# Forward pass of a graph neural network with edge features

A Trainium2 kernel in raw Bass, and a series of changes to it. Each change is traced through the code, then its result is given.

The kernel runs a graph network in phases, and `barrier` makes every engine drain and wait for the other four between phases. Within a phase each engine follows its own instruction stream over tiles of 512 rows, and semaphores whose counts grow with the step number order the engines. `run_steps` writes out the first and last steps and runs the others in a `Fori` loop, two steps an iteration, so that the buffer index `k.b` is a plain number. In the third phase the sync engine loads and stores tiles, the tensor engine does the matmuls and transposes, the scalar engine activates the loaded `p3h` tiles and moves and activates PSUM banks, and the vector and gpsimd engines do the adds and layer norms. The working buffers of a phase are cut from one `arena` by `take`; in the third phase most of those reused across engines have two halves indexed by `k.b`.

## The inputs

The reference program's inputs, by name, type and shape:

~~~text
x: float32 [50000, 256]
src: int32 [25000]
dst: int32 [25000]
edge_attr_256: float32 [25000, 256]
edge_attr_64: float32 [25000, 64]
L0_gnn_W1: float32 [256, 256]
L0_gnn_b1: float32 [256]
L0_gnn_gamma: float32 [256]
L0_gnn_beta: float32 [256]
L0_gnn_W2: float32 [256, 256]
L0_gnn_b2: float32 [256]
L0_gnn_eps: float32 [1]
L1_gnn_u: float32 [64, 128]
L1_gnn_W1: float32 [448, 512]
L1_gnn_b1: float32 [512]
L1_gnn_W2: float32 [512, 256]
L1_gnn_b2: float32 [256]
L2_gnn_W: float32 [256, 256]
L2_gnn_attn_l: float32 [8, 32]
L2_gnn_attn_r: float32 [8, 32]
L3_gnn_W: float32 [256, 256]
L3_gnn_att_src: float32 [4, 64]
L3_gnn_att_dst: float32 [4, 64]
L3_gnn_bias: float32 [256]
~~~

## The kernel

This version passes the check below. Parts that the changes do not touch are left out, as marked.

~~~python
import concourse.bass as bass
from concourse import mybir
from contextlib import ExitStack
class Step:
    def __init__(self, s, b, n):
        self.s, self.b, self.n = s, b, n
    def plus(self, d):
        t = self.b + d
        return Step(self.s + d, t % 2, self.n + t // 2)
    def known(self):
        return isinstance(self.s, int)
def run_steps(eng, total, body, start=0, peel=2, tail=2):
    first, last = (start + peel + 1) // 2, (start + total - tail) // 2
    for s in range(start, 2 * first):
        body(Step(s, s % 2, s // 2))
    with eng.Fori(first, last) as n:
        body(Step(2 * n, 0, n))
        body(Step(2 * n + 1, 1, n))
    for s in range(2 * last, start + total):
        body(Step(s, s % 2, s // 2))
def at(s):
    return Step(s, s % 2, s // 2)
class Beat:
    def __init__(self, s, i, m, period):
        self.s, self.i, self.m, self.period = s, i, m, period
    def plus(self, d):
        t = self.i + d
        return Beat(self.s + d, t % self.period, self.m + t // self.period, self.period)
    def known(self):
        return isinstance(self.s, int)
    def slot(self, n):
        return self.i % n
    def turn(self, n):
        return self.m * (self.period // n) + self.i // n
def beat(s, period):
    return Beat(s, s % period, s // period, period)
def run_beats(eng, total, body, period, peel=4, tail=4, start=0):
    first, last = -(-(start + peel) // period), (start + total - tail) // period
    for s in range(start, period * first):
# ... lines 40 to 43 left out
    for s in range(period * last, start + total):
        body(beat(s, period))
def wait(eng, sem, value):
    if not isinstance(value, int) or value > 0:
        eng.wait_ge(sem, value)
def gnn_program(nc, x, src, dst, ea256, ea64,
                w1_0, b1_0, gamma_0, beta_0, w2_0, b2_0, eps_0,
# ... lines 51 to 53 left out
    ALU = mybir.AluOpType
    ACT = mybir.ActivationFunctionType
    AXX = mybir.AxisListType.X
    P = 128
    N, D = x.shape
    E, DE = ea64.shape
    HID = w1_1.shape[1]
    H2, H3 = al_2.shape[0], as_3.shape[0]
    FH = D // P
    KH = HID // P
    J = 4
    STEP = P * J
    BIG = 1.0e30
    LN_EPS = 1e-5
    SLOPE = 0.2
    NS = -(-N // STEP)
    NLAST = (N - (NS - 1) * STEP) // J
    ES = -(-E // STEP)
    ELAST = (E - (ES - 1) * STEP) // J
    assert (NS - 1) * STEP + NLAST * J == N and (ES - 1) * STEP + ELAST * J == E
    C = J * (-(-E // (P * J)))
    EFULL = E // C
    EREM = E - EFULL * C
    CS = C // J
    assert EFULL == P - 1 and EREM > 1
    TROWS = 3 * P * (-(-(N + J * P + 1) // (3 * P)))
    TW0 = D + DE + 4
    AW = 16
    TW = D + AW
    SC, MC = D, D + AW // 2
    tab0 = nc.dram_tensor("tab0", [TROWS, TW0], F32).ap()
    tab = nc.dram_tensor("tab", [N, TW], F32).ap()
    h1_d = nc.dram_tensor("h1_d", [NS, P, FH, STEP], F32).ap()
    x2_d = nc.dram_tensor("x2_d", [N, D], F32).ap()
    x3_d = nc.dram_tensor("x3_d", [N, D], F32).ap()
    def node_view(t, k, cols=slice(None), start=0):
        if k.known() and k.s - start == NS - 1:
            a = t[(NS - 1) * STEP:N, cols].rearrange("(p j) d -> p j d", j=J)
            return a, NLAST
        a = t[0:(NS - 1) * STEP, cols].rearrange("(s p j) d -> s p j d", p=P, j=J)
        return a[k.s - start, :, :, :], P
    def live(k, total):
        return not (k.known() and k.s >= total)
    ctx = ExitStack()
    with ctx:
        def sb(name, shape, dt=F32):
            return ctx.enter_context(nc.sbuf_tensor(name, shape, dt))
        def sem(name):
            return ctx.enter_context(nc.semaphore(name))
# ... lines 103 to 131 left out
        IDX = sb("IDX", [P, 3, C], I32)
        NEG = sb("NEG", [P, C])
        CT = sb("CT", [P, P])
        fixg = sb("fixg", [P, 1], I32)
        fixs = sb("fixs", [P, 1], I32)
        ARENA = 32 * 1024
        arena = sb("arena", [P, ARENA])
        cursor = [0]
        def take(shape, dt=F32, parts=P):
            n = 1
            for d in shape:
                n *= d
            n += n % 2
            a = arena[0:parts, cursor[0]:cursor[0] + n]
            cursor[0] += n
            assert cursor[0] <= ARENA, cursor[0]
            if dt != F32:
                a = a.bitcast(dt)
            if len(shape) > 1:
                names = "abcd"[:len(shape)]
                pat = " ".join(names)
                m = 1
                for d in shape:
                    m *= d
                a = a[:, 0:m].rearrange(f"p ({pat}) -> p {pat}", **{c: d for c, d in zip(names, shape)})
            return a
        def fresh():
            cursor[0] = 0
        psum = ctx.enter_context(nc.psum_tensor("psum", [P, 8, 512], F32))
# ... lines 161 to 166 left out
        PHASES = []
        def barrier(eng, k):
            eng.drain().then_inc(s_phase, 1)
            eng.wait_ge(s_phase, 5 * k)
        fresh()
        srcI = take([ES, J], I32)
        dstI = take([ES, J], I32)
        NX, NC = 4, 8
# ... lines 175 to 199 left out
        PADROW = N + J * P
        NFILL = TROWS // (3 * P)
        def p1_sync(sp):
            sp.wait_ge(q["pad"], 2)
            for I, a in ((srcI, src), (dstI, dst)):
                sp.dma_start(I[:, 0:ES - 1, :], a[0:(ES - 1) * STEP].rearrange("(s p j) -> p s j", p=P, j=J)).then_inc(q["idx"], 16)
                sp.dma_start(I[0:ELAST, ES - 1, :], a[(ES - 1) * STEP:E].rearrange("(p j) -> p j", j=J)).then_inc(q["idx"], 16)
            sp.wait_ge(s_c["id"], 1)
            t0 = tab0.rearrange("(k p r) c -> k p (r c)", p=P, r=3)
            with sp.Fori(0, NFILL) as i:
                sp.dma_start(t0[i, :, :], zero[:, :]).then_inc(s_c["fill0"], 16)
        def p1_act_loads(act):
            loads = [(W1a[:, :, :], w1_0.rearrange("(f p) d -> p f d", p=P)),
                     (W2a[:, :, :], w2_0.rearrange("(f p) d -> p f d", p=P)),
                     (W1b[:, :, :], w1_1[0:D, :].rearrange("(f p) d -> p f d", p=P)),
                     (W1e[0:DE, :], w1_1[D:D + DE, :]),
                     (W1u[:, :], w1_1[D + DE:D + DE + P, :]),
                     (W2b[:, :, :], w2_1.rearrange("(f p) d -> p f d", p=P)),
                     (Wg[2][:, :, 0:D], w_2.rearrange("(f p) d -> p f d", p=P)),
                     (lda, w_3.rearrange("(f p) d -> p f d", p=P)),
                     (b2a[:, :], b2_0.rearrange("(a d) -> a d", a=1).to_broadcast([P, D])),
                     (b2b[:, :], b2_1.rearrange("(a d) -> a d", a=1).to_broadcast([P, D])),
                     (bias3[:, :], bias_3.rearrange("(a d) -> a d", a=1).to_broadcast([P, D])),
                     (onepe[:, :], eps_0.rearrange("(a d) -> a d", a=1).to_broadcast([P, 1])),
                     (u0[:, :], u_1[0, :].rearrange("(p a) -> p a", a=1))]
            for i, v in enumerate((b1_0, gamma_0, beta_0)):
                for f in range(FH):
                    loads.append((colv[:, i, f:f + 1], v[f * P:(f + 1) * P].rearrange("(p a) -> p a", a=1)))
            for k in range(KH):
# ... lines 229 to 232 left out
            loads += [(dI[0:EFULL, :], dst[0:EFULL * C].rearrange("(p c) -> p c", c=C)),
# ... lines 234 to 237 left out
                      (sS[EFULL:P, 0:EREM], src[EFULL * C:E].rearrange("(a c) -> a c", a=1))]
            act.wait_ge(q["pad"], 5)
            with nc.allow_non_contiguous_dma(reason="a weight vector a partition each, once"):
                for o, i in loads:
# ... lines 242 to 246 left out
        def p1_scalar(act):
            def load(k):
                b = k.slot(NX)
                wait(act, q["csum"], J * (k.s - NX + 1))
                if k.known() and k.s == ES - 1:
                    act.dma_start(eat[0:ELAST, b, :, :], ea256[(ES - 1) * STEP:E, :].rearrange("(p j) d -> p j d", j=J)).then_inc(e1_ea[b], 16)
                    act.dma_start(msg[0:ELAST, b, :, D:D + DE], ea64[(ES - 1) * STEP:E, :].rearrange("(p j) d -> p j d", j=J)).then_inc(e1_ea[b], 16)
                else:
                    act.dma_start(eat[:, b, :, :], ea_v[k.s, :, :, :]).then_inc(e1_ea[b], 16)
                    act.dma_start(msg[:, b, :, D:D + DE], ef_v[k.s, :, :, :]).then_inc(e1_ea[b], 16)
            act.wait_ge(q["ones"], 2)
            for s in range(NX - 1):
                load(beat(s, NC))
            nloads[0] = p1_act_loads(act)
            def body(k):
                if live(k.plus(NX - 1), ES):
                    load(k.plus(NX - 1))
                for j in range(J):
                    act.wait_ge(q["csum"], J * k.s + j + 1)
                    if j == 0:
                        wait(act, q["scat"], 16 * J * (k.s - NC + 1))
                    act.activation(comb[:, k.slot(NC), j, :], psum[:, 2 + j, 0:TW0], ACT.Copy).then_inc(q["comb"], 1)
# ... lines 269 to 278 left out
        def p1_gpsimd(pool):
            pool.memset(srcI[:, ES - 1, :], PADROW).then_inc(q["pad"], 1)
            pool.memset(dstI[:, ES - 1, :], 0).then_inc(q["pad"], 1)
            pool.memset(dI, N).then_inc(q["pad"], 1)
            pool.memset(dnI, N).then_inc(q["pad"], 1)
            pool.memset(sS, 0).then_inc(q["pad"], 1)
            pool.memset(zero[:, :], 0.0).then_inc(s_c["id"], 1)
            pool.memset(blank[:, :, 0:MC], 0.0).then_inc(s_c["blank"], 1)
            pool.memset(blank[:, :, MC:TW], -BIG).then_inc(s_c["blank"], 1)
            pool.memset(hold[:, :], 0.0).then_inc(q["pad"], 1)
            pool.wait_ge(q["pad"], 6)
            pool.memset(ident[:, :], 0.0).then_inc(s_c["id"], 1)
            pool.memset(early[:, :], 1.0).then_inc(s_c["id"], 1)
            pool.wait_ge(s_c["id"], 3)
# ... lines 293 to 296 left out
            pool.iota(trash4[:, :], pattern=[[P, J]], base=N, channel_multiplier=1,
                      allow_small_or_imprecise_dtypes=True).then_inc(s_c["id"], 1)
            pool.memset(expo[:, :], -0.5).then_inc(s_c["id"], 1)
            pool.memset(lneps[:, :], LN_EPS).then_inc(s_c["id"], 1)
# ... lines 301 to 322 left out
        def p1_vector(v):
# ... lines 324 to 326 left out
            v.wait_ge(q["idx"], 64)
            def first(k):
                wait(v, q["srow"], k.s - 1)
                wait(v, q["same"], J * (k.s - 1))
                v.tensor_scalar(srcF[:, k.slot(2), :], srcI[:, k.s, :], 0.0, None, ALU.add).then_inc(q["srcF"], 1)
            first(beat(0, NC))
            def body(k):
                b = k.slot(2)
                if live(k.plus(1), ES):
                    first(k.plus(1))
                v.wait_ge(q["srow"], k.s + 1)
                wait(v, q["csum"], J * (k.s - 1))
                for j in range(J):
                    v.tensor_scalar(same[:, b, j, :], psum[:, b, :], srcF[:, b, j:j + 1], None,
                                    ALU.is_equal).then_inc(q["same"], 1)
                wait(v, q["d"], k.s)
                v.tensor_tensor(out=far, in0=srcF[:, b, :], in1=trash4[:, :], op=ALU.subtract).then_inc(q["far"], 1)
                for j in range(J):
                    v.wait_ge(q["same"], J * k.s + j + 1)
                    v.tensor_tensor_reduce(out=junk[j], in0=same[:, b, j, 0:(j + 1) * P], in1=early[:, (J - 1 - j) * P:J * P], scale=1.0, scalar=0.0,
                                           op0=ALU.mult, op1=ALU.add, accum_out=cnt[:, j:j + 1]).then_inc(q["cnt"], 1)
                v.wait_ge(q["cnt"], J * (k.s + 1))
                v.wait_ge(q["far"], k.s + 1)
                v.scalar_tensor_tensor(out=fsd, in0=cnt, scalar=0.5, in1=far, op0=ALU.is_lt, op1=ALU.mult).then_inc(q["d"], 1)
                v.wait_ge(q["d"], k.s + 1)
                wait(v, q["scat"], 16 * J * (k.s - NC + 1))
                v.tensor_tensor(out=sidx[:, k.slot(NC), :], in0=fsd, in1=trash4[:, :], op=ALU.add).then_inc(q["sidx"], 1)
                v.wait_ge(e1_xg[k.slot(NX)], 16 * J * (k.turn(NX) + 1))
                v.wait_ge(e1_ea[k.slot(NX)], 32 * (k.turn(NX) + 1))
                v.tensor_tensor(out=msg[:, k.slot(NX), :, 0:D], in0=xg[:, k.slot(NX), :, :], in1=eat[:, k.slot(NX), :, :], op=ALU.mult).then_inc(q["msg"], 1)
            run_beats(v, ES, body, NC, peel=NC)
            v.wait_ge(s_c["w"], nloads[0])
# ... lines 359 to 395 left out
        def p1_tensor(pe):
# ... lines 397 to 406 left out
            def body(k):
                if live(k.plus(1), ES):
                    rows(k.plus(1))
                pe.wait_ge(q["msg"], k.s + 1)
                for j in range(J):
                    wait(pe, q["comb"], J * (k.s - 1) + j + 1)
                    for i in range(j, J):
                        last = pe.matmul(psum[:, 2 + j, 0:TW0], same[:, k.slot(2), i, j * P:(j + 1) * P], msg[:, k.slot(NX), i, :],
                                         start=(i == j), stop=(i == J - 1))
                    last.then_inc(q["csum"], 1)
# ... lines 417 to 423 left out
            for k in range(KH):
                pe.matmul(psum[:, 6, k:k + 1], W1u[:, k * P:(k + 1) * P], u0[:, :], start=True, stop=True).then_inc(q["wt"], 1)
            pe.wait_ge(s_c["prep"], 3)
            pe.matmul(psum[:, 7, 0:P], dF[:, C - 1:C].to_broadcast([P, P]), ident[:, :], start=True, stop=True).then_inc(q["row"], 1)
        fresh()
        p2x = take([4, J, D])
# ... lines 430 to 437 left out
        NB = 4
# ... lines 439 to 441 left out
        USES = [(NS + NB - 1 - b) // NB for b in range(NB)]
        def p2_sync(sp):
            r = p2
            def store(k):
                sp.wait_ge(r["h1"], FH * (k.s + 1))
                sp.dma_start(h1_d[k.s, :, :, :], h1[:, k.slot(4), :, :]).then_inc(n_w[k.slot(4)], 16)
            def body(k):
                b = k.slot(4)
                wait(sp, r["h"], k.s - 3)
                a, n = node_view(x, k)
                sp.dma_start(p2x[0:n, b, :, :], a).then_inc(n_x[b], 16)
                a, n = node_view(tab0, k, slice(0, D))
                sp.dma_start(p2a[0:n, b, :, :], a).then_inc(n_t[b], 16)
                if not (k.known() and k.s < 5):
                    store(k.plus(-5))
# ... lines 457 to 461 left out
        def p2_vector(v):
            r = p2
            def h(k):
                b = k.slot(4)
                v.wait_ge(n_x[b], 16 * (k.turn(4) + 1))
                v.wait_ge(n_t[b], 16 * (k.turn(4) + 1))
                wait(v, r["tr"], k.s - 1)
                v.scalar_tensor_tensor(out=p2h[:, k.slot(2), :, :], in0=p2x[:, b, :, :], scalar=onepe[:, 0:1], in1=p2a[:, b, :, :],
                                       op0=ALU.mult, op1=ALU.add).then_inc(r["h"], 1)
            h(beat(0, 4))
            h(beat(1, 4))
            def body(k):
                if live(k.plus(2), NS):
                    h(k.plus(2))
                for g in range(FH):
                    v.wait_ge(r["h1"], FH * k.s + g + 1)
                    a = h1[:, k.slot(4), g, :]
                    if k.known() and k.s == NS - 1:
                        a = a.rearrange("p (j q) -> p j q", j=J)[:, :, 0:NLAST]
                    v.wait_ge(s_c["id"], 8)
                    v.bn_stats(st[:, g, k.s, :], a).then_inc(r["st"], 1)
# ... lines 483 to 488 left out
            v.wait_ge(r["sq"], 1)
            v.tensor_tensor(out=bnA[:, :], in0=tA[:, :, 0], in1=colv[:, 1, :], op=ALU.mult).then_inc(r["fin"], 1)
            v.wait_ge(r["fin"], FH + 2)
            v.tensor_tensor(out=bnB[:, :], in0=mvb[:, :, 0], in1=bnA[:, :], op=ALU.mult).then_inc(r["fin"], 1)
            v.wait_ge(r["fin"], FH + 3)
            v.tensor_tensor(out=bnB[:, :], in0=colv[:, 2, :], in1=bnB[:, :], op=ALU.subtract).then_inc(r["fin"], 1)
# ... lines 495 to 497 left out
        def p2_scalar(act):
            r = p2
            def evac(k):
                b = k.slot(2)
                act.wait_ge(r["tr"], k.s + 1)
                wait(act, r["mm"], FH * (k.s - 1))
                for f in range(FH):
                    act.activation(hT[:, b, f, :], psum[:, 2 * b + f, :], ACT.Copy).then_inc(r["hT"], 1)
            evac(beat(0, 4))
            def body(k):
                if live(k.plus(1), NS):
                    evac(k.plus(1))
                wait(act, n_w[k.slot(4)], 16 * k.turn(4))
                wait(act, r["st"], FH * (k.s - 3))
                for g in range(FH):
                    act.wait_ge(r["mm"], FH * k.s + g + 1)
                    act.activation(h1[:, k.slot(4), g, :], psum[:, 4 + 2 * k.slot(2) + g, :], ACT.Identity, bias=colv[:, 0, g:g + 1]).then_inc(r["h1"], 1)
            run_beats(act, NS, body, 4)
        def p2_tensor(pe):
            r = p2
            def tr(k):
                b = k.slot(2)
                pe.wait_ge(r["h"], k.s + 1)
                wait(pe, r["hT"], FH * (k.s - 1))
                for f in range(FH):
                    for j in range(J):
                        last = pe.transpose(psum[:, 2 * b + f, j * P:(j + 1) * P], p2h[:, b, j, f * P:(f + 1) * P], ident[:, :])
                last.then_inc(r["tr"], 1)
            tr(beat(0, 4))
            def body(k):
                b = k.slot(2)
                if live(k.plus(1), NS):
                    tr(k.plus(1))
                pe.wait_ge(r["hT"], FH * (k.s + 1))
                wait(pe, r["h1"], FH * (k.s - 1))
                for g in range(FH):
                    for f in range(FH):
                        last = pe.matmul(psum[:, 4 + 2 * b + g, :], W1a[:, f, g * P:(g + 1) * P], hT[:, b, f, :],
                                         start=(f == 0), stop=(f == FH - 1))
                    last.then_inc(r["mm"], 1)
            run_beats(pe, NS, body, 4)
        def linker(eng, sm, k, per_step):
            c = [0]
            def link(ins):
                c[0] += 1
                assert c[0] <= per_step
                ins.then_inc(sm, 1)
                eng.wait_ge(sm, k.s * per_step + c[0])
            return link
        class Norm:
# ... lines 548 to 554 left out
            def stats(self, v, k, r):
                for j in range(J):
                    v.bn_stats(self.st[:, j, :], r[:, j, :]).then_inc(self.s["st"], 1)
                wait(v, self.s["ve"], k.s)
                v.wait_ge(self.s["st"], J * (k.s + 1))
                v.memset(self.hold, 0.0)
                for j in range(J):
                    v.bn_aggr(self.mv[:, j, :], self.st[:, j, :]).then_inc(self.s["mv"], 1)
# ... lines 563 to 566 left out
                pool.wait_ge(self.s["ve"], k.s + 1)
                pool.tensor_tensor(out=self.rs, in0=self.ve, in1=expo[:, :], op=ALU.pow).then_inc(self.s["rs"], 1)
            def scale(self, v, k, r, y):
                v.wait_ge(self.s["rs"], k.s + 1)
                for j in range(J):
                    v.tensor_scalar(y[:, j, :], r[:, j, :], self.mv[:, j, 0:1], self.rs[:, j:j + 1],
                                    ALU.subtract, ALU.mult).then_inc(self.s["y"], 1)
        fresh()
        p3h = take([2, FH, STEP])
        p3y = take([FH, STEP])
        p3x = take([2, J, D])
        p3e = take([2, J, DE + 4])
        em = take([2, J, 2, DE])
        rc = take([J])
        rA = take([J, D])
        x1 = take([2, J, D])
        x1b = take([2, J, D])
        x1T = take([FH, STEP])
        eT = take([STEP])
        hid = take([KH, STEP])
        x2 = take([2, J, D])
        lnA = Norm({k: sem(f"lnA_{k}") for k in ("st", "mv", "ve", "rs", "y")})
        lnB = Norm({k: sem(f"lnB_{k}") for k in ("st", "mv", "ve", "rs", "y")})
        p3 = {k: sem(f"p3_{k}") for k in ("y", "xb", "mmA", "rA", "mx", "rc", "em", "tr", "T", "hidw", "hidr",
                                          "x1b", "mmB", "rB", "pad")}
        p3_h = [sem(f"p3_h{b}") for b in range(2)]
        p3_x = [sem(f"p3_x{b}") for b in range(2)]
        p3_e = [sem(f"p3_e{b}") for b in range(2)]
        p3_w = [sem(f"p3_w{b}") for b in range(2)]
        p3_fill = sem("p3_fill")
        BA, BT, BR, BB = 0, 2, 3, 6
        RING = 3
        def outA(j):
            return psum[:, BA + j // 2, (j % 2) * D:(j % 2 + 1) * D]
        def outB(j):
            return psum[:, BB + j // 2, (j % 2) * D:(j % 2 + 1) * D]
        def p3_sync(sp):
            sp.wait_ge(s_c["blank"], 2)
            def store(k):
                sp.wait_ge(lnB.s["y"], J * (k.s + 1))
                a, n = node_view(x2_d, k)
                sp.dma_start(a, x2[0:n, k.b, :, :]).then_inc(p3_w[k.b], 16)
            def body(k):
                wait(sp, p3["y"], FH * (k.s - 1))
                sp.dma_start(p3h[:, k.b, :, :], h1_d[k.s, :, :, :]).then_inc(p3_h[k.b], 16)
                wait(sp, p3["rA"], 2 * (k.s - 1))
                a, n = node_view(x, k)
                sp.dma_start(p3x[0:n, k.b, :, :], a).then_inc(p3_x[k.b], 16)
                wait(sp, p3["em"], k.s - 1)
                a, n = node_view(tab0, k, slice(D, TW0))
                sp.dma_start(p3e[0:n, k.b, :, :], a).then_inc(p3_e[k.b], 16)
                a, n = node_view(tab, k)
                sp.dma_start(a, blank[0:n, :, :]).then_inc(p3_fill, 16)
                if not (k.known() and k.s < 4):
                    store(k.plus(-4))
            run_steps(sp, NS, body, peel=4)
            for s in range(NS - 4, NS):
                store(Step(s, s % 2, s // 2))
            for b in range(2):
                sp.wait_ge(p3_w[b], 16 * ((NS + 1 - b) // 2))
            sp.wait_ge(p3_fill, 16 * NS)
        def p3_gpsimd(pool):
            def xb(k):
                pool.wait_ge(p3_x[k.b], 16 * (k.n + 1))
                pool.tensor_tensor(out=p3x[:, k.b, :, :], in0=p3x[:, k.b, :, :],
                                   in1=b2a[:, :].rearrange("p (a d) -> p a d", a=1).to_broadcast([P, J, D]), op=ALU.add).then_inc(p3["xb"], 1)
            def x1_b(k):
                pool.wait_ge(lnA.s["y"], J * (k.s + 1))
                wait(pool, lnB.s["y"], J * (k.s - 1))
                pool.tensor_tensor(out=x1b[:, k.b, :, :], in0=x1[:, k.b, :, :],
                                   in1=b2b[:, :].rearrange("p (a d) -> p a d", a=1).to_broadcast([P, J, D]), op=ALU.add).then_inc(p3["x1b"], 1)
            for s in range(2):
                xb(at(s))
                lnA.rstd(pool, at(s))
                x1_b(at(s))
            xb(at(2))
            def body(k):
                if live(k.plus(2), NS):
                    lnA.rstd(pool, k.plus(2))
                lnB.rstd(pool, k)
                if live(k.plus(3), NS):
                    xb(k.plus(3))
                if live(k.plus(2), NS):
                    x1_b(k.plus(2))
            run_steps(pool, NS, body, tail=3)
        def p3_scalar(act):
            def y(k):
                act.wait_ge(p3_h[k.b], 16 * (k.n + 1))
                wait(act, p3["mmA"], J * k.s)
                for f in range(FH):
                    act.activation(p3y[:, f, :], p3h[:, k.b, f, :], ACT.Relu, bias=bnB[:, f:f + 1], scale=bnA[:, f:f + 1]).then_inc(p3["y"], 1)
            def evac(k):
                for f in range(FH):
                    act.wait_ge(p3["tr"], (FH + 1) * k.s + f + 1)
                    act.activation(x1T[:, f, :], psum[:, BT, :], ACT.Copy).then_inc(p3["T"], 1)
                act.wait_ge(p3["tr"], (FH + 1) * (k.s + 1))
                act.activation(eT, psum[:, BT, :], ACT.Copy).then_inc(p3["T"], 1)
            def relu(k):
                wait(act, p3["mmB"], J * k.s)
                for c in range(KH):
                    act.wait_ge(p3["hidw"], KH * k.s + c + 1)
                    act.activation(hid[:, c, :], psum[:, BR + c % RING, :], ACT.Relu, bias=hbias[:, c:c + 1]).then_inc(p3["hidr"], 1)
            y(at(0))
            y(at(1))
            evac(at(0))
            y(at(2))
            def body(k):
                relu(k)
                if live(k.plus(1), NS):
                    evac(k.plus(1))
                if live(k.plus(3), NS):
                    y(k.plus(3))
            run_steps(act, NS, body, tail=3)
        def p3_vector(v):
            def first(k):
                v.wait_ge(p3_e[k.b], 16 * (k.n + 1))
                v.tensor_scalar(rc, p3e[:, k.b, :, DE], 1.0, None, ALU.max).then_inc(p3["mx"], 1)
                v.wait_ge(p3["mx"], k.s + 1)
                v.reciprocal(rc, rc).then_inc(p3["rc"], 1)
                v.wait_ge(p3["rc"], k.s + 1)
                wait(v, p3["tr"], (FH + 1) * (k.s - 1))
                v.tensor_tensor(out=em[:, k.b, :, 0, :], in0=p3e[:, k.b, :, 0:DE],
                                in1=rc.rearrange("p (j a) -> p j a", a=1).to_broadcast([P, J, DE]), op=ALU.mult).then_inc(p3["em"], 1)
                v.wait_ge(p3["xb"], k.s + 1)
                for i in range(2):
                    v.wait_ge(p3["mmA"], J * k.s + 2 * i + 2)
                    v.tensor_tensor(out=rA[:, 2 * i:2 * i + 2, :], in0=psum[:, BA + i, :].rearrange("p (j d) -> p j d", j=2),
                                    in1=p3x[:, k.b, 2 * i:2 * i + 2, :], op=ALU.add).then_inc(p3["rA"], 1)
                v.wait_ge(p3["rA"], 2 * (k.s + 1))
                lnA.stats(v, k, rA)
                wait(v, p3["x1b"], k.s - 1)
                wait(v, p3["tr"], (FH + 1) * (k.s - 1))
                lnA.scale(v, k, rA, x1[:, k.b, :, :])
            def second(k):
                v.wait_ge(p3["x1b"], k.s + 1)
                wait(v, p3_w[k.b], 16 * k.n)
                for i in range(2):
                    v.wait_ge(p3["mmB"], J * k.s + 2 * i + 2)
                    v.tensor_tensor(out=x1b[:, k.b, 2 * i:2 * i + 2, :], in0=psum[:, BB + i, :].rearrange("p (j d) -> p j d", j=2),
                                    in1=x1b[:, k.b, 2 * i:2 * i + 2, :], op=ALU.add).then_inc(p3["rB"], 1)
                v.wait_ge(p3["rB"], 2 * (k.s + 1))
                lnB.stats(v, k, x1b[:, k.b, :, :])
                lnB.scale(v, k, x1b[:, k.b, :, :], x2[:, k.b, :, :])
            v.memset(em, 0.0).then_inc(p3["pad"], 1)
            v.memset(W1e[DE:P, :], 0.0).then_inc(p3["pad"], 1)
            v.wait_ge(p3["pad"], 2)
            first(at(0))
            first(at(1))
            def body(k):
                if live(k.plus(2), NS):
                    first(k.plus(2))
                second(k)
            run_steps(v, NS, body)
        def p3_tensor(pe):
            def mmA(k):
                pe.wait_ge(p3["y"], FH * (k.s + 1))
                wait(pe, p3["rA"], 2 * k.s)
                for j in range(J):
                    for f in range(FH):
                        last = pe.matmul(outA(j), p3y[:, f, j * P:(j + 1) * P], W2a[:, f, :], start=(f == 0), stop=(f == FH - 1))
                    last.then_inc(p3["mmA"], 1)
            def tr_x(k, f):
                wait(pe, p3["T"], (FH + 1) * k.s + f)
                pe.wait_ge(lnA.s["y"], J * (k.s + 1))
                for j in range(J):
                    last = pe.transpose(psum[:, BT, j * P:(j + 1) * P], x1[:, k.b, j, f * P:(f + 1) * P], ident[:, :])
                last.then_inc(p3["tr"], 1)
            def tr_e(k):
                pe.wait_ge(p3["T"], (FH + 1) * k.s + FH)
                pe.wait_ge(p3["em"], k.s + 1)
                for j in range(J):
                    last = pe.transpose(psum[:, BT, j * P:(j + 1) * P], em[:, k.b, j, :, :].rearrange("p a d -> p (a d)"), ident[:, :])
                last.then_inc(p3["tr"], 1)
            def chunk(c):
                o = psum[:, BR + c % RING, :]
                pe.matmul(o, W1e[:, c * P:(c + 1) * P], eT, start=True, stop=False)
                for f in range(FH):
                    last = pe.matmul(o, W1b[:, f, c * P:(c + 1) * P], x1T[:, f, :], start=False, stop=(f == FH - 1))
                last.then_inc(p3["hidw"], 1)
            def hidden(k):
                pe.wait_ge(p3["T"], (FH + 1) * (k.s + 1))
                wait(pe, p3["hidr"], KH * k.s)
                chunk(0)
                chunk(1)
                chunk(2)
                pe.wait_ge(p3["hidr"], KH * k.s + 1)
                chunk(3)
            def mmB(k, j):
                wait(pe, p3["rB"], 2 * k.s)
                for c in range(KH):
                    if c == KH - 1:
                        pe.wait_ge(p3["hidr"], KH * (k.s + 1))
                    elif c == 0:
                        pe.wait_ge(p3["hidr"], KH * (k.s + 1) - 1)
                    last = pe.matmul(outB(j), hid[:, c, j * P:(j + 1) * P], W2b[:, c, :], start=(c == 0), stop=(c == KH - 1))
                last.then_inc(p3["mmB"], 1)
            mmA(at(0))
            mmA(at(1))
            for f in range(FH):
                tr_x(at(0), f)
            tr_e(at(0))
            def body(k):
                nxt = k.plus(1)
                hidden(k)
                if live(k.plus(2), NS):
                    mmA(k.plus(2))
                for j in range(J):
                    if live(nxt, NS):
                        if j < FH:
                            tr_x(nxt, j)
                        elif j == FH:
                            tr_e(nxt)
                    mmB(k, j)
            run_steps(pe, NS, body)
        PHASES.append((p1_sync, p1_scalar, p1_gpsimd, p1_vector, p1_tensor))
        PHASES.append((p2_sync, p2_scalar, p2_gpsimd, p2_vector, p2_tensor))
        PHASES.append((p3_sync, p3_scalar, p3_gpsimd, p3_vector, p3_tensor))
        once = {k: sem(f"g_{k}") for k in ("zero", "end", "old", "mb", "zb", "mx", "mt", "z2", "wx", "f0", "tw", "wT", "car", "new", "fr", "fix")}
        edge2 = {k: sem(f"g_{k}") for k in
                 ("tr", "ev", "mm", "eL", "e", "q", "M", "d", "w", "sA", "s", "A", "B", "S")}
        NG = 4
        gs = [sem(f"g_g{b}") for b in range(NG)]
        sc = [sem(f"g_s{b}") for b in range(NG)]
        def edge_pass(L, xtab, H):
            fresh()
            HD = D // H
# ... lines 793 to 812 left out
            T = L - 1
# ... lines 814 to 816 left out
            AHEAD = 3
            def g_sync(sp):
                pass
            def g_gpsimd(pool):
                pool.memset(row, 0.0).then_inc(r["zero"], 1)
                def gather(s):
                    wait(pool, r["tr"], J * (s - NG + 1))
                    for j in range(J):
                        c = (s - S0) * J + j
# ... lines 826 to 828 left out
                def scatter(s):
                    pool.wait_ge(r["S"], J * (s + 1))
                    for j in range(J):
                        c = (s - S0) * J + j
                        pool.indirect_dma_start(out=tab[:, :], out_offset=bass.IndirectOffsetOnAxis(ap=IDX[:, 2, c:c + 1], axis=0),
                                                in_=row[:, s % NG, j, :], in_offset=None, bounds_check=N - 1, oob_is_err=False).then_inc(sc[s % NG], 16)
                for s in range(S0, S0 + AHEAD):
                    gather(s)
# ... lines 837 to 846 left out
                pool.indirect_dma_start(out=tab[:, :], out_offset=bass.IndirectOffsetOnAxis(ap=fixs[:, 0:1], axis=0),
                                        in_=newrow[:, :], in_offset=None, bounds_check=N - 1, oob_is_err=False).then_inc(r["fix"], 16)
                pool.wait_ge(r["fix"], 16 * T)
            def g_tensor(pe):
                def tr(k, j):
                    if j == 0:
                        pe.wait_ge(gs[k.slot(4)], 16 * 2 * J * (k.turn(4) + 1))
                    wait(pe, r["ev"], J * k.s + j - 1)
                    for i, a in enumerate((xs, xd)):
                        for f in range(FH):
                            last = pe.transpose(psum[:, j % 2, (2 * i + f) * P:(2 * i + f + 1) * P], a[:, k.slot(4), j, f * P:(f + 1) * P], ident[:, :])
                    last.then_inc(r["tr"], 1)
                def mm(k, j):
                    pe.wait_ge(r["ev"], J * k.s + j + 1)
# ... lines 861 to 869 left out
                def body(k):
                    for j in range(J):
                        if j + 1 < J:
                            tr(k, j + 1)
                        elif live(k.plus(1), S1):
                            tr(k.plus(1), 0)
                        mm(k, j)
# ... lines 877 to 892 left out
            def g_scalar(act):
                def ev(k, j):
                    act.wait_ge(r["tr"], J * k.s + j + 1)
                    wait(act, r["mm"], J * k.s + j - 1)
                    act.activation(xT[:, j % 2, :, :], psum[:, j % 2, :].rearrange("p (i n) -> p i n", n=P), ACT.Copy).then_inc(r["ev"], 1)
# ... lines 898 to 902 left out
                def body(k):
                    for j in range(1, J):
                        ev(k, j)
                    if live(k.plus(1), S1):
                        ev(k.plus(1), 0)
                    ex(k)
# ... lines 909 to 916 left out
            def g_vector(v):
                v.wait_ge(r["zero"], T)
                def body(k):
# ... lines 920 to 922 left out
                    v.wait_ge(r["mm"], J * (k.s + 1))
                    v.tensor_scalar(eL, scores, SLOPE, None, ALU.mult).then_inc(r["eL"], 1)
                    v.wait_ge(r["eL"], k.s + 1)
                    v.tensor_tensor(out=ee, in0=scores, in1=eL, op=ALU.max).then_inc(r["e"], 1)
# ... lines 927 to 938 left out
                    for j in range(J):
                        wait(v, r["s"], J * k.s + j)
                        v.tensor_tensor(out=tS[:, j, :], in0=prev(j, SC, SC + H), in1=ww[:, b, 0, j, :], op=ALU.mult).then_inc(r["sA"], 1)
                        v.wait_ge(r["sA"], J * k.s + j + 1)
                        v.tensor_tensor(out=row[:, c, j, SC:SC + H], in0=tS[:, j, :], in1=ww[:, b, 1, j, :], op=ALU.add).then_inc(r["s"], 1)
                    for j in range(J):
                        wait(v, r["S"], J * k.s + j)
                        v.tensor_tensor(out=row[:, c, j, 0:D].rearrange("p (h c) -> p h c", h=H),
                                        in0=prev(j, 0, D).rearrange("p (h c) -> p h c", h=H), in1=heads(ww[:, b, 0, j, :]), op=ALU.mult).then_inc(r["A"], 1)
                        v.tensor_tensor(out=tB[:, j % 2, :].rearrange("p (h c) -> p h c", h=H),
                                        in0=psum[:, F0 + j, 0:D].rearrange("p (h c) -> p h c", h=H), in1=heads(ww[:, b, 1, j, :]), op=ALU.mult).then_inc(r["B"], 1)
                        v.wait_ge(r["A"], J * k.s + j + 1)
                        v.wait_ge(r["B"], J * k.s + j + 1)
# ... lines 952 to 957 left out
                v.tensor_tensor(out=zb, in0=psum[:, 0:H // 4, :].rearrange("p a (h n) -> p (a h) n", n=P),
                                in1=CT[:, :].rearrange("p (a n) -> p a n", a=1).to_broadcast([P, H, P]), op=ALU.add).then_inc(r["zb"], 1)
                v.wait_ge(r["zb"], T)
                v.tensor_reduce(mx, zb, AXX, ALU.max).then_inc(r["mx"], 1)
# ... lines 962 to 964 left out
                v.wait_ge(r["mt"], T)
                v.tensor_tensor(out=zb, in0=zb, in1=mt.rearrange("p (h a) -> p h a", a=1).to_broadcast([P, H, P]), op=ALU.subtract).then_inc(r["z2"], 1)
                v.tensor_tensor(out=mx, in0=oldrow[:, MC:MC + H], in1=mt, op=ALU.subtract).then_inc(r["z2"], 1)
                v.wait_ge(r["f0"], T)
# ... lines 969 to 981 left out
        def node_pass(L, xin, xout, H):
            fresh()
            HD = D // H
# ... lines 985 to 1008 left out
            Z = (L - 2) * NS
# ... lines 1010 to 1014 left out
                def store(k):
                    b = k.slot(NB)
                    sp.wait_ge(r["y"], J * (k.s + Z + 1))
                    a, n = node_view(xout, k)
                    sp.dma_start(a, y[0:n, b, :, :]).then_inc(n_w[b], 16)
                def body(k):
                    b = k.slot(NB)
                    wait(sp, r["r"], k.s + Z - NB + 1)
                    a, n = node_view(xin, k)
                    sp.dma_start(xt[0:n, b, :, :], a).then_inc(n_x[b], 16)
                    wait(sp, r["o"], k.s + Z - NB + 1)
                    a, n = node_view(tab, k)
                    sp.dma_start(tt[0:n, b, :, :], a).then_inc(n_t[b], 16)
                    if not (k.known() and k.s < NB + 1):
                        store(k.plus(-NB - 1))
# ... lines 1030 to 1049 left out
                def body(k):
                    tr(k)
                    mm(k)
# ... lines 1053 to 1067 left out
                def evac(k):
                    act.wait_ge(r["tr"], k.s + 1)
                    wait(act, r["mm"], J * k.s)
                    for f in range(FH):
                        act.activation(xT[:, f, :], psum[:, f, :], ACT.Copy).then_inc(r["xT"], 1)
# ... lines 1073 to 1083 left out
                def body(k):
                    if L == 3 and live(k.plus(2), NS):
                        exps(k.plus(2))
                    if not (k.known() and k.s == 0):
                        normed(act, k.plus(-1))
                    if L == 3 and live(k.plus(3), NS):
                        evac(k.plus(3))
                    if live(k.plus(1), NS):
                        relu_exp(act, k.plus(1))
# ... lines 1093 to 1120 left out
                def body(k):
                    rstd(pool, k)
                    if live(k.plus(2), NS):
                        weighted(k.plus(2))
# ... lines 1125 to 1177 left out
                def body(k):
                    b = k.slot(2)
                    if L == 2 and live(k.plus(2), NS):
                        factors2(k.plus(2))
                    v.wait_ge(r["ex"], k.s + Z + 1)
                    wait(v, r["y"], J * (k.s + Z - 1))
                    v.scalar_tensor_tensor(out=rr[:, b, :, :], in0=ex[:, b, :, :], scalar=-1.0, in1=o[:, k.slot(NB), :, :], op0=ALU.add, op1=ALU.max).then_inc(r["elu"], 1)
                    v.wait_ge(r["elu"], k.s + Z + 1)
                    slot_wait(v, n_x, k, 1)
                    v.scalar_tensor_tensor(out=rr[:, b, :, :], in0=xt[:, k.slot(NB), :, :], scalar=float(L - 1), in1=rr[:, b, :, :], op0=ALU.mult, op1=ALU.add).then_inc(r["r"], 1)
                    if not (k.known() and k.s == 0):
                        shift(k.plus(-1))
                    v.wait_ge(r["r"], k.s + Z + 1)
                    wait(v, r["mv"], J * (k.s + Z))
                    for j in range(J):
                        v.bn_stats(st[:, j, :], rr[:, b, j, :]).then_inc(r["st"], 1)
                    if L == 3 and live(k.plus(2), NS):
                        factors3(k.plus(2))
                    v.wait_ge(r["st"], J * (k.s + Z + 1))
                    v.memset(gap, 0.0)
                    for j in range(J):
                        v.bn_aggr(mv[:, b, j, :], st[:, j, :]).then_inc(r["mv"], 1)
                    if L == 3 and live(k.plus(2), NS):
                        shares3(k.plus(2))
# ... lines 1202 to 1233 left out
_INS = ["x", "src", "dst", "edge_attr_256", "edge_attr_64",
# ... lines 1235 to 1238 left out
def kernel(**inputs):
# ... lines 1240 to 1245 left out
    for name in _INS:
        a = np.ascontiguousarray(inputs[name])
        arrays[f"in_{name}"] = a
        args.append(nc.dram_tensor(f"in_{name}", a.shape, mb.dt.from_np(a.dtype), kind="ExternalInput").ap())
    out = nc.dram_tensor("out_x", inputs["x"].shape, mb.dt.float32, kind="ExternalOutput").ap()
# ... lines 1251 to 1254 left out
~~~

## The check

Each version is built for the chip and then run in the instruction-level simulator with its race detector on. The run must end, and the outputs must be finite and agree with the reference within bounds. A version can fail by a data race (a PSUM bank conflict among them), a semaphore race, a deadlock, NaN or inf, wrong values, a read of memory that it has not written, or a refusal by the build. The simulator fills memory that was never written with NaN and refuses most reads of bytes that still belong to an earlier tile.

## Change 1, to the kernel above

~~~diff
--- before.py
+++ after.py
@@ -9,8 +9,8 @@
         return Step(self.s + d, t % 2, self.n + t // 2)
     def known(self):
         return isinstance(self.s, int)
-def run_steps(eng, total, body, start=0, peel=2, tail=2):
-    first, last = (start + peel + 1) // 2, (start + total - tail) // 2
+def run_steps(eng, total, body, start=0, peel=2):
+    first, last = (start + peel + 1) // 2, (start + total - 2) // 2
     for s in range(start, 2 * first):
         body(Step(s, s % 2, s // 2))
     with eng.Fori(first, last) as n:
@@ -213,6 +213,7 @@
                      (W2a[:, :, :], w2_0.rearrange("(f p) d -> p f d", p=P)),
                      (W1b[:, :, :], w1_1[0:D, :].rearrange("(f p) d -> p f d", p=P)),
                      (W1e[0:DE, :], w1_1[D:D + DE, :]),
+                     (W1e[DE:P, :], w1_1[D:D + DE, :]),
                      (W1u[:, :], w1_1[D + DE:D + DE + P, :]),
                      (W2b[:, :, :], w2_1.rearrange("(f p) d -> p f d", p=P)),
                      (Wg[2][:, :, 0:D], w_2.rearrange("(f p) d -> p f d", p=P)),
@@ -576,7 +577,7 @@
         p3y = take([FH, STEP])
         p3x = take([2, J, D])
         p3e = take([2, J, DE + 4])
-        em = take([2, J, 2, DE])
+        em = take([J, 2, DE])
         rc = take([J])
         rA = take([J, D])
         x1 = take([2, J, D])
@@ -588,7 +589,7 @@
         lnA = Norm({k: sem(f"lnA_{k}") for k in ("st", "mv", "ve", "rs", "y")})
         lnB = Norm({k: sem(f"lnB_{k}") for k in ("st", "mv", "ve", "rs", "y")})
         p3 = {k: sem(f"p3_{k}") for k in ("y", "xb", "mmA", "rA", "mx", "rc", "em", "tr", "T", "hidw", "hidr",
-                                          "x1b", "mmB", "rB", "pad")}
+                                          "x1b", "mmB", "rB")}
         p3_h = [sem(f"p3_h{b}") for b in range(2)]
         p3_x = [sem(f"p3_x{b}") for b in range(2)]
         p3_e = [sem(f"p3_e{b}") for b in range(2)]
@@ -648,7 +649,7 @@
                     xb(k.plus(3))
                 if live(k.plus(2), NS):
                     x1_b(k.plus(2))
-            run_steps(pool, NS, body, tail=3)
+            run_steps(pool, NS, body, peel=2)
         def p3_scalar(act):
             def y(k):
                 act.wait_ge(p3_h[k.b], 16 * (k.n + 1))
@@ -676,7 +677,7 @@
                     evac(k.plus(1))
                 if live(k.plus(3), NS):
                     y(k.plus(3))
-            run_steps(act, NS, body, tail=3)
+            run_steps(act, NS, body, peel=2)
         def p3_vector(v):
             def first(k):
                 v.wait_ge(p3_e[k.b], 16 * (k.n + 1))
@@ -684,9 +685,9 @@
                 v.wait_ge(p3["mx"], k.s + 1)
                 v.reciprocal(rc, rc).then_inc(p3["rc"], 1)
                 v.wait_ge(p3["rc"], k.s + 1)
-                wait(v, p3["tr"], (FH + 1) * (k.s - 1))
-                v.tensor_tensor(out=em[:, k.b, :, 0, :], in0=p3e[:, k.b, :, 0:DE],
-                                in1=rc.rearrange("p (j a) -> p j a", a=1).to_broadcast([P, J, DE]), op=ALU.mult).then_inc(p3["em"], 1)
+                wait(v, p3["tr"], (FH + 1) * k.s)
+                v.tensor_tensor(out=em, in0=p3e[:, k.b, :, 0:DE].rearrange("p j (a d) -> p j a d", a=1).to_broadcast([P, J, 2, DE]),
+                                in1=rc.rearrange("p (j a d) -> p j a d", a=1, d=1).to_broadcast([P, J, 2, DE]), op=ALU.mult).then_inc(p3["em"], 1)
                 v.wait_ge(p3["xb"], k.s + 1)
                 for i in range(2):
                     v.wait_ge(p3["mmA"], J * k.s + 2 * i + 2)
@@ -707,9 +708,6 @@
                 v.wait_ge(p3["rB"], 2 * (k.s + 1))
                 lnB.stats(v, k, x1b[:, k.b, :, :])
                 lnB.scale(v, k, x1b[:, k.b, :, :], x2[:, k.b, :, :])
-            v.memset(em, 0.0).then_inc(p3["pad"], 1)
-            v.memset(W1e[DE:P, :], 0.0).then_inc(p3["pad"], 1)
-            v.wait_ge(p3["pad"], 2)
             first(at(0))
             first(at(1))
             def body(k):
@@ -735,22 +733,27 @@
                 pe.wait_ge(p3["T"], (FH + 1) * k.s + FH)
                 pe.wait_ge(p3["em"], k.s + 1)
                 for j in range(J):
-                    last = pe.transpose(psum[:, BT, j * P:(j + 1) * P], em[:, k.b, j, :, :].rearrange("p a d -> p (a d)"), ident[:, :])
+                    last = pe.transpose(psum[:, BT, j * P:(j + 1) * P], em[:, j, :, :].rearrange("p a d -> p (a d)"), ident[:, :])
                 last.then_inc(p3["tr"], 1)
-            def chunk(c):
-                o = psum[:, BR + c % RING, :]
-                pe.matmul(o, W1e[:, c * P:(c + 1) * P], eT, start=True, stop=False)
+            def edges(c):
+                h = (c % 2) * DE
+                pe.matmul(psum[:, BR + c % RING, :], W1e[h:h + DE, c * P:(c + 1) * P], eT[h:h + DE, :], start=True, stop=False)
+            def nodes(c):
                 for f in range(FH):
-                    last = pe.matmul(o, W1b[:, f, c * P:(c + 1) * P], x1T[:, f, :], start=False, stop=(f == FH - 1))
+                    last = pe.matmul(psum[:, BR + c % RING, :], W1b[:, f, c * P:(c + 1) * P], x1T[:, f, :], start=False, stop=(f == FH - 1))
                 last.then_inc(p3["hidw"], 1)
             def hidden(k):
                 pe.wait_ge(p3["T"], (FH + 1) * (k.s + 1))
                 wait(pe, p3["hidr"], KH * k.s)
-                chunk(0)
-                chunk(1)
-                chunk(2)
+                edges(0)
+                edges(1)
+                nodes(0)
+                nodes(1)
                 pe.wait_ge(p3["hidr"], KH * k.s + 1)
-                chunk(3)
+                edges(2)
+                edges(3)
+                nodes(2)
+                nodes(3)
             def mmB(k, j):
                 wait(pe, p3["rB"], 2 * k.s)
                 for c in range(KH):
@@ -777,7 +780,7 @@
                         elif j == FH:
                             tr_e(nxt)
                     mmB(k, j)
-            run_steps(pe, NS, body)
+            run_steps(pe, NS, body, peel=2)
         PHASES.append((p1_sync, p1_scalar, p1_gpsimd, p1_vector, p1_tensor))
         PHASES.append((p2_sync, p2_scalar, p2_gpsimd, p2_vector, p2_tensor))
         PHASES.append((p3_sync, p3_scalar, p3_gpsimd, p3_vector, p3_tensor))
~~~

The change fills both halves of `em` and `W1e` with data so that `edges` contracts over one half, cuts `em` to one buffer, and drops the `tail` argument of `run_steps`. Two things are to be checked: whether every `xb(k.plus(3))` and `y(k.plus(3))` issued inside `Fori` names a step below `NS`, and whether each write of `em` follows the previous step's `tr_e`.

`run_steps` now computes `last` as `(start + total - 2) // 2`, and the last step inside `Fori` is `2 * last - 1`. With the 50000 rows of `x`, `NS` is 98, which is even. For an odd `NS` the dropped `tail=3` would give the same `last`, so it matters only for an even one. For an even `NS` that step is `NS - 3`, and `k.plus(3)` names step `NS`. The step is not `known()` there, so `live` returns true, and both `xb` and `y` are issued for it.

`y` then waits for `p3_h[0]` at `16 * (NS // 2 + 1)`, while `p3_sync` issues only `NS // 2` even-step loads. The scalar engine stops, with `relu` of step `NS - 2` behind that wait. `hidden` of step `NS - 2` waits for `p3["hidr"]` at `KH * k.s + 1`, which that `relu` would give. `mmB` of that step is never issued, and `second` stays at its wait for `p3["mmB"]` at `J * k.s + 2`. `xb` stops the gpsimd engine likewise.

`em` is written after `wait(v, p3["tr"], (FH + 1) * k.s)`, a count that `tr_e` of the previous step completes, so that place is ordered. The phase still never ends.

Verdict: it deadlocks.

Result: the version deadlocked.

~~~text
DeadlockException: Deadlock detected!
simulate(): machine quiescent with 36 timeline(s) still parked — deadlock:
  core 0 I-10154: parked on SemWait { wait: SyncWait { sync_type: semaphore, id: 177, ant_name: Some("p3_mmB"), wait_mode: sem_ge_imm, wait_value: Some(386), wait_reg: None }, receive_overhead_ns: 7 }
  core 0 I-10156: parked on DeviceAcquire { device: Engine { engine: DVE, component: WAIT_STAGE }, role: OTHER, parts: DeviceParts { mask: 65535, mode: 0 } }
  core 0 I-10158: parked on DeviceAcquire { device: Engine { engine: DVE, component: WAIT_STAGE }, role: OTHER, parts: DeviceParts { mask: 65535, mode: 0 } }
  core 0 I-10159: parked on DeviceAcquire { device: Engine { engine: DVE, component: WAIT_STAGE }, role: OTHER, parts: DeviceParts { mask: 65535, mode: 0 } }
[cut]
~~~

## Change 2, to the kernel above

~~~diff
--- before.py
+++ after.py
@@ -213,6 +213,7 @@
                      (W2a[:, :, :], w2_0.rearrange("(f p) d -> p f d", p=P)),
                      (W1b[:, :, :], w1_1[0:D, :].rearrange("(f p) d -> p f d", p=P)),
                      (W1e[0:DE, :], w1_1[D:D + DE, :]),
+                     (W1e[DE:P, :], w1_1[D:D + DE, :]),
                      (W1u[:, :], w1_1[D + DE:D + DE + P, :]),
                      (W2b[:, :, :], w2_1.rearrange("(f p) d -> p f d", p=P)),
                      (Wg[2][:, :, 0:D], w_2.rearrange("(f p) d -> p f d", p=P)),
@@ -588,7 +589,7 @@
         lnA = Norm({k: sem(f"lnA_{k}") for k in ("st", "mv", "ve", "rs", "y")})
         lnB = Norm({k: sem(f"lnB_{k}") for k in ("st", "mv", "ve", "rs", "y")})
         p3 = {k: sem(f"p3_{k}") for k in ("y", "xb", "mmA", "rA", "mx", "rc", "em", "tr", "T", "hidw", "hidr",
-                                          "x1b", "mmB", "rB", "pad")}
+                                          "x1b", "mmB", "rB")}
         p3_h = [sem(f"p3_h{b}") for b in range(2)]
         p3_x = [sem(f"p3_x{b}") for b in range(2)]
         p3_e = [sem(f"p3_e{b}") for b in range(2)]
@@ -685,8 +686,8 @@
                 v.reciprocal(rc, rc).then_inc(p3["rc"], 1)
                 v.wait_ge(p3["rc"], k.s + 1)
                 wait(v, p3["tr"], (FH + 1) * (k.s - 1))
-                v.tensor_tensor(out=em[:, k.b, :, 0, :], in0=p3e[:, k.b, :, 0:DE],
-                                in1=rc.rearrange("p (j a) -> p j a", a=1).to_broadcast([P, J, DE]), op=ALU.mult).then_inc(p3["em"], 1)
+                v.tensor_tensor(out=em[:, k.b, :, :, :], in0=p3e[:, k.b, :, 0:DE].rearrange("p j (a d) -> p j a d", a=1).to_broadcast([P, J, 2, DE]),
+                                in1=rc.rearrange("p (j a d) -> p j a d", a=1, d=1).to_broadcast([P, J, 2, DE]), op=ALU.mult).then_inc(p3["em"], 1)
                 v.wait_ge(p3["xb"], k.s + 1)
                 for i in range(2):
                     v.wait_ge(p3["mmA"], J * k.s + 2 * i + 2)
@@ -707,9 +708,6 @@
                 v.wait_ge(p3["rB"], 2 * (k.s + 1))
                 lnB.stats(v, k, x1b[:, k.b, :, :])
                 lnB.scale(v, k, x1b[:, k.b, :, :], x2[:, k.b, :, :])
-            v.memset(em, 0.0).then_inc(p3["pad"], 1)
-            v.memset(W1e[DE:P, :], 0.0).then_inc(p3["pad"], 1)
-            v.wait_ge(p3["pad"], 2)
             first(at(0))
             first(at(1))
             def body(k):
@@ -737,20 +735,25 @@
                 for j in range(J):
                     last = pe.transpose(psum[:, BT, j * P:(j + 1) * P], em[:, k.b, j, :, :].rearrange("p a d -> p (a d)"), ident[:, :])
                 last.then_inc(p3["tr"], 1)
-            def chunk(c):
-                o = psum[:, BR + c % RING, :]
-                pe.matmul(o, W1e[:, c * P:(c + 1) * P], eT, start=True, stop=False)
+            def edges(c):
+                h = (c % 2) * DE
+                pe.matmul(psum[:, BR + c % RING, :], W1e[h:h + DE, c * P:(c + 1) * P], eT[h:h + DE, :], start=True, stop=False)
+            def nodes(c):
                 for f in range(FH):
-                    last = pe.matmul(o, W1b[:, f, c * P:(c + 1) * P], x1T[:, f, :], start=False, stop=(f == FH - 1))
+                    last = pe.matmul(psum[:, BR + c % RING, :], W1b[:, f, c * P:(c + 1) * P], x1T[:, f, :], start=False, stop=(f == FH - 1))
                 last.then_inc(p3["hidw"], 1)
             def hidden(k):
                 pe.wait_ge(p3["T"], (FH + 1) * (k.s + 1))
                 wait(pe, p3["hidr"], KH * k.s)
-                chunk(0)
-                chunk(1)
-                chunk(2)
+                edges(0)
+                edges(1)
+                nodes(0)
+                nodes(1)
                 pe.wait_ge(p3["hidr"], KH * k.s + 1)
-                chunk(3)
+                edges(2)
+                edges(3)
+                nodes(2)
+                nodes(3)
             def mmB(k, j):
                 wait(pe, p3["rB"], 2 * k.s)
                 for c in range(KH):
~~~

The change loads the edge weights into both halves of `W1e`, writes both halves of `em`, drops the memsets, and splits `chunk` into `edges` and `nodes`. Two things are to be checked: whether every element of `em` and `W1e` that the tensor engine reads has been written, and whether each `edges` matmul opens its bank of the `RING` only after `relu` has read the previous contents.

`em[:, k.b, :, :, :]` is the output of a multiply whose inputs are both broadcast to `[P, J, 2, DE]`, so both halves of each row are written. A transposed row of `2 * DE` fills 128 partitions, so `DE` is 64, and `eT` holds the same 64 rows twice. `W1e[0:DE, :]` and `W1e[DE:P, :]` come from two entries of `loads`, and `p1_vector` waits on `s_c["w"]` for `nloads[0]`. `edges` contracts 64 written rows at partition 0 or 64, against equal weights. Nothing reads the zeros that the memsets supplied.

The ring is banks 3, 4 and 5. `wait(pe, p3["hidr"], KH * k.s)` covers every read of the previous step, so `edges(0)`, `edges(1)` and `edges(2)` may open banks 3, 4 and 5. `edges(3)` reopens bank 3 after the wait at `KH * k.s + 1`, when `relu` has read chunk 0.

The Trainium skill's PSUM page says that a start clears its bank's written bits; the two groups open together always lie in different banks. `nodes` increments `hidw` in the order 0 to 3 that `relu` awaits.

Verdict: it passes the check.

Result: the version passed the check.

## Change 3, on top of change 2

~~~diff
--- before.py
+++ after.py
@@ -577,7 +577,7 @@
         p3y = take([FH, STEP])
         p3x = take([2, J, D])
         p3e = take([2, J, DE + 4])
-        em = take([2, J, 2, DE])
+        em = take([J, 2, DE])
         rc = take([J])
         rA = take([J, D])
         x1 = take([2, J, D])
@@ -618,10 +618,10 @@
                 sp.dma_start(p3e[0:n, k.b, :, :], a).then_inc(p3_e[k.b], 16)
                 a, n = node_view(tab, k)
                 sp.dma_start(a, blank[0:n, :, :]).then_inc(p3_fill, 16)
-                if not (k.known() and k.s < 4):
-                    store(k.plus(-4))
+                if not (k.known() and k.s < 3):
+                    store(k.plus(-3))
             run_steps(sp, NS, body, peel=4)
-            for s in range(NS - 4, NS):
+            for s in (NS - 3, NS - 2, NS - 1):
                 store(Step(s, s % 2, s // 2))
             for b in range(2):
                 sp.wait_ge(p3_w[b], 16 * ((NS + 1 - b) // 2))
@@ -685,8 +685,8 @@
                 v.wait_ge(p3["mx"], k.s + 1)
                 v.reciprocal(rc, rc).then_inc(p3["rc"], 1)
                 v.wait_ge(p3["rc"], k.s + 1)
-                wait(v, p3["tr"], (FH + 1) * (k.s - 1))
-                v.tensor_tensor(out=em[:, k.b, :, :, :], in0=p3e[:, k.b, :, 0:DE].rearrange("p j (a d) -> p j a d", a=1).to_broadcast([P, J, 2, DE]),
+                wait(v, p3["tr"], (FH + 1) * k.s)
+                v.tensor_tensor(out=em, in0=p3e[:, k.b, :, 0:DE].rearrange("p j (a d) -> p j a d", a=1).to_broadcast([P, J, 2, DE]),
                                 in1=rc.rearrange("p (j a d) -> p j a d", a=1, d=1).to_broadcast([P, J, 2, DE]), op=ALU.mult).then_inc(p3["em"], 1)
                 v.wait_ge(p3["xb"], k.s + 1)
                 for i in range(2):
@@ -733,7 +733,7 @@
                 pe.wait_ge(p3["T"], (FH + 1) * k.s + FH)
                 pe.wait_ge(p3["em"], k.s + 1)
                 for j in range(J):
-                    last = pe.transpose(psum[:, BT, j * P:(j + 1) * P], em[:, k.b, j, :, :].rearrange("p a d -> p (a d)"), ident[:, :])
+                    last = pe.transpose(psum[:, BT, j * P:(j + 1) * P], em[:, j, :, :].rearrange("p a d -> p (a d)"), ident[:, :])
                 last.then_inc(p3["tr"], 1)
             def edges(c):
                 h = (c % 2) * DE
~~~

The change cuts `em` from two buffers to one, with a matching wait on `p3["tr"]`, and has `p3_sync` store each `x2` tile three steps late instead of four. Two things are to be checked: whether the wait in `first` on `(FH + 1) * k.s` can be met before the tensor engine needs that step, and whether `store(k.plus(-3))` waits only on work whose loads are already issued.

`p3["tr"]` gains three counts a step, two from `tr_x` and one from `tr_e`, so `(FH + 1) * k.s` is reached when `tr_e` of step k-1 completes. The Trainium skill's TensorE page states that matmuls, of which a transpose is one, complete in program order, so every read of the old `em` is over. The vector engine issues `first` of step k in its body k-2, and the tensor engine issues `tr_e` of k-1 in its own body k-2. That body needs `y` of step k, `em`, `rA` and `lnA.s["y"]` of step k-1, the `T` counts of `evac` up to k-1, `relu` of k-2 and `rB` of k-3. None of them comes from `first` of step k, so the wait is met.

At body k of `p3_sync`, loads 0 to k are issued. `store(k.plus(-3))` needs `second` of k-3, which stands behind `first` of k-1. On the scalar engine `relu` of k-3 precedes `y` of k, and on gpsimd `lnB.rstd` of k-3 precedes `xb` of k. Nothing past load k-1 is needed. The bodies store steps 0 to `NS - 4`, and the closing list stores the remaining three.

Verdict: it passes the check.

Result: the version passed the check.

## Change 4, on top of change 3

~~~diff
--- before.py
+++ after.py
@@ -618,10 +618,10 @@
                 sp.dma_start(p3e[0:n, k.b, :, :], a).then_inc(p3_e[k.b], 16)
                 a, n = node_view(tab, k)
                 sp.dma_start(a, blank[0:n, :, :]).then_inc(p3_fill, 16)
-                if not (k.known() and k.s < 3):
-                    store(k.plus(-3))
+                if not (k.known() and k.s < 4):
+                    store(k.plus(-4))
             run_steps(sp, NS, body, peel=4)
-            for s in (NS - 3, NS - 2, NS - 1):
+            for s in range(NS - 4, NS):
                 store(Step(s, s % 2, s // 2))
             for b in range(2):
                 sp.wait_ge(p3_w[b], 16 * ((NS + 1 - b) // 2))
@@ -633,7 +633,7 @@
                                    in1=b2a[:, :].rearrange("p (a d) -> p a d", a=1).to_broadcast([P, J, D]), op=ALU.add).then_inc(p3["xb"], 1)
             def x1_b(k):
                 pool.wait_ge(lnA.s["y"], J * (k.s + 1))
-                wait(pool, lnB.s["y"], J * (k.s - 1))
+                wait(pool, p3["rB"], 2 * (k.s - 1))
                 pool.tensor_tensor(out=x1b[:, k.b, :, :], in0=x1[:, k.b, :, :],
                                    in1=b2b[:, :].rearrange("p (a d) -> p a d", a=1).to_broadcast([P, J, D]), op=ALU.add).then_inc(p3["x1b"], 1)
             for s in range(2):
~~~

The change returns the `x2` stores to a lag of four steps and makes `x1_b` wait on `p3["rB"]` instead of `lnB.s["y"]`. Two things are to be checked: whether the `p3_w` wait in `second` can be met at the four-step lag, and whether `x1_b` overwrites a half of `x1b` only after `lnB.stats` and `lnB.scale` have finished reading it.

`second` of step k waits for `p3_w[k.b]` at `16 * k.n`, which the store of step k-2 completes. That store stands in body k+2 of `p3_sync`, behind loads whose waits need `y` and `first` of step k. The vector engine runs that `first` two bodies before `second`, so the wait is met at the four-step lag.

`x1b` has two halves, and `x1_b` of step 2 rewrites half 0. The new wait is for `p3["rB"]` at 2, the two adds of `second` of step 0. After those adds `lnB.stats` and `lnB.scale` still read the same half. The other wait, `lnA.s["y"]` at `J * 3`, is met by `first` of step 2, which the vector engine runs before `second` of step 0.

On gpsimd, body 0 issues `lnB.rstd` of step 0, `xb` of step 3, then `x1_b` of step 2. `lnB.scale` waits only for `rs` from that `rstd`. The Trainium skill's architecture page says that engines run in parallel and synchronize only through semaphores, and none orders the `tensor_scalar` reads of `scale` against the rewrite: a data race on `x1b`.

Verdict: it fails with a data race.

Result: the version failed with a data race.

~~~text
RaceCondition: Single-core race (core 0)
READ(arena) without proper synchronization with prior op WRITE(arena) which is Pool instruction #429, but this READ is only synchronized with Pool instructions through #427.
Prior Instruction I-4415 :  PL TensorTensor wait:S[p3_rB]>=2 out=[dt.float32@arena_set+9252:[[32768, 128], [1, 1024]]] in=[dt.float32@arena_set+7204:[[32768, 128], [1, 1024]], dt.float32@b2b_set:[[256, 128], [0, 4], [1, 256]]] op=AluOpType.add  update:S[p3_x1b]++1
[cut]
~~~

## Change 5, on top of change 3

~~~diff
--- before.py
+++ after.py
@@ -618,10 +618,10 @@
                 sp.dma_start(p3e[0:n, k.b, :, :], a).then_inc(p3_e[k.b], 16)
                 a, n = node_view(tab, k)
                 sp.dma_start(a, blank[0:n, :, :]).then_inc(p3_fill, 16)
-                if not (k.known() and k.s < 3):
-                    store(k.plus(-3))
+                if not (k.known() and k.s < 4):
+                    store(k.plus(-4))
             run_steps(sp, NS, body, peel=4)
-            for s in (NS - 3, NS - 2, NS - 1):
+            for s in range(NS - 4, NS):
                 store(Step(s, s % 2, s // 2))
             for b in range(2):
                 sp.wait_ge(p3_w[b], 16 * ((NS + 1 - b) // 2))
@@ -677,7 +677,7 @@
                     evac(k.plus(1))
                 if live(k.plus(3), NS):
                     y(k.plus(3))
-            run_steps(act, NS, body, tail=3)
+            run_steps(act, NS, body, peel=2)
         def p3_vector(v):
             def first(k):
                 v.wait_ge(p3_e[k.b], 16 * (k.n + 1))
~~~

The change returns the `x2` stores to a lag of four steps and runs the scalar engine's `run_steps` with `peel=2` and the default tail in place of `tail=3`. Two things are to be checked: whether the four-step lag still lets `second` meet its wait on `p3_w`, and whether `y(k.plus(3))` in the last `Fori` iteration names a step below `NS`.

`second` of step k needs the store of step k-2, which at a lag of four stands in body k+2 of `p3_sync`. The load waits before it need `y` and `first` of step k, and `first` runs two vector bodies before `second`. The lag holds.

The scalar engine's `run_steps` now has the default tail, so `last` is `(NS - 2) // 2` and the last step inside `Fori` is `2 * last - 1`. For an odd `NS` both tails give the same `last`, so `tail=3` matters only for an even one. For an even `NS` that step is `NS - 3`, with b = 1, and `plus(3)` gives step `NS`, buffer 0 and n = `NS // 2`. `live` returns true because the step is not `known()`. `y` waits for `p3_h[0]` at `16 * (NS // 2 + 1)`, and `p3_sync` issues just `NS // 2` loads into that half.

`relu` of step `NS - 2` is behind this wait. `hidden` of that step stops at `p3["hidr"]` for `KH * k.s + 1`, so `mmB` is not issued, and `second` stops at `p3["mmB"]` for `J * k.s + 2`. No load is left to release `y`: a deadlock.

Verdict: it deadlocks.

Result: the version deadlocked.

~~~text
DeadlockException: Deadlock detected!
simulate(): machine quiescent with 36 timeline(s) still parked — deadlock:
  core 0 I-10182: parked on SemWait { wait: SyncWait { sync_type: semaphore, id: 177, ant_name: Some("p3_mmB"), wait_mode: sem_ge_imm, wait_value: Some(386), wait_reg: None }, receive_overhead_ns: 7 }
  core 0 I-10184: parked on DeviceAcquire { device: Engine { engine: DVE, component: WAIT_STAGE }, role: OTHER, parts: DeviceParts { mask: 65535, mode: 0 } }
  core 0 I-10186: parked on DeviceAcquire { device: Engine { engine: DVE, component: WAIT_STAGE }, role: OTHER, parts: DeviceParts { mask: 65535, mode: 0 } }
  core 0 I-10187: parked on DeviceAcquire { device: Engine { engine: DVE, component: WAIT_STAGE }, role: OTHER, parts: DeviceParts { mask: 65535, mode: 0 } }
[cut]
~~~

## Change 6, on top of change 3

~~~diff
--- before.py
+++ after.py
@@ -618,10 +618,10 @@
                 sp.dma_start(p3e[0:n, k.b, :, :], a).then_inc(p3_e[k.b], 16)
                 a, n = node_view(tab, k)
                 sp.dma_start(a, blank[0:n, :, :]).then_inc(p3_fill, 16)
-                if not (k.known() and k.s < 3):
-                    store(k.plus(-3))
+                if not (k.known() and k.s < 4):
+                    store(k.plus(-4))
             run_steps(sp, NS, body, peel=4)
-            for s in (NS - 3, NS - 2, NS - 1):
+            for s in range(NS - 4, NS):
                 store(Step(s, s % 2, s // 2))
             for b in range(2):
                 sp.wait_ge(p3_w[b], 16 * ((NS + 1 - b) // 2))
@@ -633,7 +633,7 @@
                                    in1=b2a[:, :].rearrange("p (a d) -> p a d", a=1).to_broadcast([P, J, D]), op=ALU.add).then_inc(p3["xb"], 1)
             def x1_b(k):
                 pool.wait_ge(lnA.s["y"], J * (k.s + 1))
-                wait(pool, lnB.s["y"], J * (k.s - 1))
+                wait(pool, p3["rB"], 2 * (k.s - 1))
                 pool.tensor_tensor(out=x1b[:, k.b, :, :], in0=x1[:, k.b, :, :],
                                    in1=b2b[:, :].rearrange("p (a d) -> p a d", a=1).to_broadcast([P, J, D]), op=ALU.add).then_inc(p3["x1b"], 1)
             for s in range(2):
@@ -649,7 +649,7 @@
                     xb(k.plus(3))
                 if live(k.plus(2), NS):
                     x1_b(k.plus(2))
-            run_steps(pool, NS, body, tail=3)
+            run_steps(pool, NS, body, peel=2)
         def p3_scalar(act):
             def y(k):
                 act.wait_ge(p3_h[k.b], 16 * (k.n + 1))
@@ -677,7 +677,7 @@
                     evac(k.plus(1))
                 if live(k.plus(3), NS):
                     y(k.plus(3))
-            run_steps(act, NS, body, tail=3)
+            run_steps(act, NS, body, peel=2)
         def p3_vector(v):
             def first(k):
                 v.wait_ge(p3_e[k.b], 16 * (k.n + 1))
@@ -780,7 +780,7 @@
                         elif j == FH:
                             tr_e(nxt)
                     mmB(k, j)
-            run_steps(pe, NS, body)
+            run_steps(pe, NS, body, peel=2)
         PHASES.append((p1_sync, p1_scalar, p1_gpsimd, p1_vector, p1_tensor))
         PHASES.append((p2_sync, p2_scalar, p2_gpsimd, p2_vector, p2_tensor))
         PHASES.append((p3_sync, p3_scalar, p3_gpsimd, p3_vector, p3_tensor))
~~~

The change restores the four-step store lag, makes `x1_b` wait on `p3["rB"]`, and gives the gpsimd and scalar `run_steps` calls the default tail. Two things are to be checked: whether `xb(k.plus(3))` and `y(k.plus(3))` inside `Fori` stay below step `NS`, and whether `lnB.stats` and `lnB.scale` have finished with a half of `x1b` before `x1_b` rewrites it.

With the default tail the last step inside `Fori` is `2 * ((NS - 2) // 2) - 1`. For an odd `NS` this is `NS - 4`; for an even one it is `NS - 3`, and `k.plus(3)` names step `NS`, which `live` admits because the step is not `known()`. `xb` and `y` would then await loads that `p3_sync` never issues. That fault lies at the end of the loop. The body of step 0 comes first.

In that body the gpsimd engine issues `lnA.rstd` of step 2, `lnB.rstd` of step 0, `xb` of step 3 and `x1_b` of step 2. `x1_b` rewrites half 0 of `x1b` after `lnA.s["y"]` reaches `J * 3` and `p3["rB"]` reaches 2. `first` of step 2 gives the former before `second` of step 0 begins, and the two adds of that `second` give the latter.

`lnB.scale` of step 0 comes after those adds. Its four `tensor_scalar` instructions read half 0 of `x1b` and wait only for `rs`, produced before `x1_b` in the gpsimd stream. `x1_b` awaits nothing that `lnB.scale` of step 0 increments, so the rewrite and the reads are unordered: a data race.

Verdict: it fails with a data race.

Result: the version failed with a data race.

~~~text
RaceCondition: Single-core race (core 0)
READ(arena) without proper synchronization with prior op WRITE(arena) which is Pool instruction #429, but this READ is only synchronized with Pool instructions through #427.
Prior Instruction I-4381 :  PL TensorTensor wait:S[p3_rB]>=2 out=[dt.float32@arena_set+9252:[[32768, 128], [1, 1024]]] in=[dt.float32@arena_set+7204:[[32768, 128], [1, 1024]], dt.float32@b2b_set:[[256, 128], [0, 4], [1, 256]]] op=AluOpType.add  update:S[p3_x1b]++1
[cut]
~~~
